# A change to a kernel

A Trainium2 kernel in raw Bass. Each change is traced through the code before it is run; then its result is given, and at the end why.

## The inputs

From the reference program:

~~~python
kernel_name = 'mk_adaln_d1_jaxref_r4_ee35c0'
~~~

The reference program's inputs, by name, type and shape:

~~~text
L0_attn_x: float32 [2, 2048, 256]
L0_attn_Wq: float32 [256, 1024]
L0_attn_Wk: float32 [256, 1024]
L0_attn_Wv: float32 [256, 1024]
L0_attn_Wo: float32 [1024, 256]
L0_ffn_g1: float32 [256]
L0_ffn_g2: float32 [256]
L0_ffn_Wq: float32 [256, 256]
L0_ffn_Wkc: float32 [64, 256]
L0_ffn_Wvc: float32 [64, 256]
L0_ffn_Wo: float32 [256, 256]
L0_ffn_Wr: float32 [8, 256]
L0_ffn_expert_bias: float32 [8]
L0_ffn_sW1: float32 [256, 256]
L0_ffn_sW2: float32 [256, 256]
L0_ffn_sW3: float32 [256, 256]
L0_ffn_eW1: float32 [8, 256, 256]
L0_ffn_eW2: float32 [8, 256, 256]
L0_ffn_eW3: float32 [8, 256, 256]
L0_c: float32 [2, 256]
L0_wmod: float32 [256, 1536]
~~~

## The kernel

This version passes the check below. Parts that the changes do not touch are left out, as marked.

~~~python
from contextlib import ExitStack
import concourse.bass as bass
from concourse import mybir
ALU = mybir.AluOpType
ACT = mybir.ActivationFunctionType
AX = mybir.AxisListType
F32 = mybir.dt.float32
F32R = mybir.dt.float32r
BF16 = mybir.dt.bfloat16
P = 128
D = 256
KD = D // P
NB = 2
SEQ = 2048
# ... lines 15 to 23 left out
DH = 64
WIN = 64
HP = H1 // 2
# ... lines 27 to 29 left out
H2 = 4
KT = SEQ // P
NE = 8
# ... lines 33 to 93 left out
def floor_gate(nc, dve, gate, size, s_g):
    nc.vector.tensor_scalar(size, gate, -1.0, 0.25, ALU.mult, ALU.max).then_inc(s_g, 1)
# ... lines 96 to 98 left out
    nc.vector.tensor_scalar(gate, gate, 0.0, 2.0, ALU.is_ge, ALU.mult).then_inc(s_g, 1)
# ... lines 100 to 102 left out
    nc.vector.tensor_tensor(gate, gate, size, ALU.mult).then_inc(s_g, 1)
def n_of(rows):
    return NB * len(rows)
def newton_rsqrt(nc, dve, root, var, scratch, wait, done):
    nc.vector.tensor_tensor(scratch, root, root, ALU.mult).then_inc(done, 1)
    wait(1)
    nc.vector.scalar_tensor_tensor(out=scratch, in0=var, scalar=-0.5, in1=scratch, op0=ALU.mult, op1=ALU.mult).then_inc(done, 1)
    wait(2)
    nc.vector.scalar_tensor_tensor(out=root, in0=scratch, scalar=1.5, in1=root, op0=ALU.add, op1=ALU.mult).then_inc(done, 1)
    wait(3)
def windowed_attention(nc, sems, A, x1):
    with ExitStack() as ctx:
        sb = lambda n, s, d: ctx.enter_context(nc.sbuf_tensor("wa_" + n, s, d))
        bank = lambda n: ctx.enter_context(nc.psum_tensor("wa_" + n, [P, 512], F32))
        wqkv = [sb(f"wqkv{s}", [P, KD, 3 * H1 * DH], F32R) for s in ("hi", "lo")]
        wo = [sb(f"wo{s}", [P, H1, D], F32R) for s in ("hi", "lo")]
        ident = sb("ident", [P, P], F32)
# ... lines 120 to 122 left out
        with ExitStack() as c2:
# ... lines 124 to 149 left out
            def _(act):
                mscalar(act)
                for i, (src, (hi, lo)) in enumerate(parts):
                    act.wait_ge(s_w, 16 * (i + 1 if i < 4 else 6 + 2 * (i - 4)))
                    nc.scalar.copy(hi, src).then_inc(s_hi, 1)
# ... lines 155 to 167 left out
            def _(pool):
                nc.gpsimd.memset(ident[:], 0.0).then_inc(s_id, 1)
# ... lines 170 to 195 left out
        RING = CT
        prob = sb("prob", [P, RING, 2, 2 * P], F32)
        nmax = sb("nmax", [P, RING, 2], F32)
        rsum = sb("rsum", [P, RING, 2], F32)
        rinv = sb("rinv", [P, RING, 2], F32)
        PTW = (CT + 1) * SW
        pT = [sb(f"pT{s}", [P, 2, PTW], F32R) for s in ("hi", "lo")]
        oT = [sb(f"oT{s}", [P, 2, CH], F32R) for s in ("hi", "lo")]
        b_q, b_k = bank("b_q"), bank("b_k")
        b_s = [bank("b_s0"), bank("b_s1")]
        b_t, b_o = bank("b_t"), bank("b_o")
# ... lines 207 to 209 left out
        S = {n: sems.take("wa_" + n) for n in names}
        PER = dict(x=16, xr=16, bn=CT, ag=CT, nwt=3, var=1, sd=1, rs=1, xn=CT, hm=CT, h=CT, hT=KD, hhi=KD, hlo=KD,
                   vp=2 * CT, vhi=2 * CT, vlo=2 * CT, vhalo=32, s=HP * CT, ttr=HP * CT, exp=HP * CT, rc=HP * CT,
                   pn=HP * CT, t=HP * CT, thi=HP * CT, tlo=HP * CT, pv=2 * HP, ohi=2 * HP, olo=2 * HP, wo=2 * HP,
# ... lines 214 to 219 left out
            def need(name, n, apart=False):
                eng.wait_ge(S[name], START + m * PER[name] + (n if following else max(n, 0)))
                if apart or eng is nc.sync:
                    eng.sem_inc(S["carrier"], 1)
# ... lines 224 to 239 left out
        def _(sp):
# ... lines 241 to 243 left out
            def value_halo(nxt, half):
                nxt("pv", 8 * half - 8)
                nxt("vhalo", 16 * half)
                sp.dma_start(v_st[WIN:P, 0, 8 * half:8 * half + 8, :].bitcast(F32),
                             v_st[WIN:P, CT, 8 * half:8 * half + 8, :].bitcast(F32)).then_inc(S["vhalo"], 16)
# ... lines 249 to 258 left out
            def first(nxt, m):
# ... lines 260 to 280 left out
        def _(pool):
# ... lines 282 to 285 left out
            nc.gpsimd.memset(prob[:, :, :, 0:WIN], 0.0).then_inc(S["init"], 1)
            nc.gpsimd.memset(mask0[:], 0.0).then_inc(S["init"], 1)
            def modulate(nxt, m, t):
                nxt("xn", t + 1, apart=True)
                nc.gpsimd.tensor_tensor(xa[:, t, :], xa[:, t, :], of_batch(m, 1), ALU.mult).then_inc(S["hm"], 1)
                nxt("hm", t + 1, apart=True)
                nc.gpsimd.tensor_tensor(xa[:, t, :], xa[:, t, :], of_batch(m, 0), ALU.add).then_inc(S["h"], 1)
            def first(nxt, m):
                for t in range(CT):
                    modulate(nxt, m, t)
            def body(need, nxt, g, m):
                for i in range(HP):
                    for t in range(CT):
# ... lines 299 to 303 left out
                        x.then_inc(S["pn"], 1)
# ... lines 305 to 310 left out
        def _(act):
            def exp(need, i, t):
                n = CT * i + t
                need("ttr", n + 1)
                for hd in range(2):
                    p = prob[:, n % RING, hd, WIN:]
                    x = nc.scalar.activation(p, p, ACT.Exp, bias=nmax[:, n % RING, hd:hd + 1], scale=-1.0,
                                             accum_out=rsum[:, n % RING, hd:hd + 1])
                x.then_inc(S["exp"], 1)
            def t_hi(need, i, t):
                need("t", CT * i + t + 1)
                need("pv", 2 * i)
                for a, e, at in pt_places(t):
                    x = nc.scalar.copy(pT[0][:, :, at:at + e - a],
                                       b_t[:, 0:2 * KW].rearrange("p (h n) -> p h n", h=2)[:, :, a:e])
                x.then_inc(S["thi"], 1)
            def q_hi(need, i):
# ... lines 328 to 330 left out
                nc.scalar.copy(q_st[0:64, 1, :], b_q[64:P, :]).then_inc(S["qhi"], 1)
            def k_hi(need, i):
# ... lines 333 to 336 left out
                nc.scalar.copy(kk[64:P, 0, 1, WIN:WIN + CH], b_k[64:P, :]).then_inc(S["khi"], 1)
            def o_hi(need, i, hd):
                need("pv", 2 * i + hd + 1)
                need("wo", 2 * (i - 1) + hd + 1)
                nc.scalar.copy(oT[0][:, hd, :], b_o[:]).then_inc(S["ohi"], 1)
# ... lines 342 to 344 left out
            def h_hi(nxt, k):
                nxt("hT", k + 1)
                nc.scalar.copy(hT[0][:, k, :], (b_k, b_q)[k][:]).then_inc(S["hhi"], 1)
            def v_hi(nxt, n):
                half, t = n // CT, n % CT
# ... lines 350 to 353 left out
            def first(nxt, m):
# ... lines 355 to 406 left out
        def _(dve):
            for w in range(2):
                nc.vector.memset(pT[w][:].bitcast(F32), 0.0).then_inc(S["init"], 1)
            dve.wait_ge(S["init"], INIT)
            def lo(out, psum, hi, sem=None):
                x = nc.vector.tensor_tensor(out, psum, hi.bitcast(F32), ALU.subtract)
                if sem:
                    x.then_inc(S[sem], 1)
# ... lines 415 to 424 left out
            def recip(need, i, t):
                n = CT * i + t
                need("exp", n + 1)
                nc.vector.reciprocal(rinv[:, n % RING, :], rsum[:, n % RING, :]).then_inc(S["rc"], 1)
            def t_lo(need, i, t):
                need("thi", CT * i + t + 1)
                pl = pt_places(t)
                for a, e, at in pl:
                    lo(pT[1][:, :, at:at + e - a], b_t[:, 0:2 * KW].rearrange("p (h n) -> p h n", h=2)[:, :, a:e],
                       pT[0][:, :, at:at + e - a], "tlo" if (a, e, at) == pl[-1] else None)
            def q_lo(need, i):
                need("qhi", i + 1)
                lo(q_st[64:P, 0, :], b_q[0:64, :], q_st[0:64, 0, :])
                lo(q_st[64:P, 1, :], b_q[64:P, :], q_st[0:64, 1, :], "qlo")
            def k_lo(need, i):
                need("khi", i + 1)
                lo(kk[0:64, 1, 0, WIN:WIN + CH], b_k[0:64, :], kk[0:64, 0, 0, WIN:WIN + CH])
                lo(kk[64:P, 1, 1, WIN:WIN + CH], b_k[64:P, :], kk[64:P, 0, 1, WIN:WIN + CH], "klo")
            def o_lo(need, i, hd):
                need("ohi", 2 * i + hd + 1)
                lo(oT[1][:, hd, :], b_o[:], oT[0][:, hd, :], "olo")
# ... lines 446 to 449 left out
            def variances(nxt):
                for t in range(CT):
                    nxt("bn", t + 1, apart=True)
# ... lines 453 to 460 left out
            def normalise(nxt):
                for t in range(CT):
                    nc.vector.tensor_scalar(xa[:, t, :], xa[:, t, :], mv[:, t, 0:1], rstd[:, t:t + 1],
                                            ALU.subtract, ALU.mult).then_inc(S["xn"], 1)
# ... lines 465 to 467 left out
            def v_lo(nxt, n):
                half, t = n // CT, n % CT
                nxt("vhi", n + 1)
                lo(v_st[:, t + 1, 8 * half:8 * half + 8, DH:P], (b_q, b_k)[n % 2][:].rearrange("p (h n) -> p h n", h=8),
                   v_st[:, t + 1, 8 * half:8 * half + 8, 0:DH], "vlo")
            def first(nxt, m):
# ... lines 474 to 476 left out
                normalise(nxt)
# ... lines 478 to 483 left out
            def body(need, nxt, g, m):
# ... lines 485 to 487 left out
                for i in range(HP + 1):
                    now, last = i < HP, i > 0
                    if last:
                        t_lo(need, i - 1, 0)
                        t_lo(need, i - 1, 1)
# ... lines 493 to 498 left out
                    if last:
                        t_lo(need, i - 1, 2)
# ... lines 501 to 506 left out
                    if last:
                        t_lo(need, i - 1, 3)
# ... lines 509 to 530 left out
                    if i == 3:
                        inverse_roots(nxt)
                        normalise(nxt)
# ... lines 534 to 541 left out
                for t in range(CT):
                    need("res2", t - 1)
                    nc.vector.tensor_tensor(gated[:, t % 2, :], b_wo[t // 2][:, D * (t % 2):D * (t % 2) + D],
                                            of_batch(g, 2), ALU.mult).then_inc(S["res1"], 1)
                    need("res1", t + 1)
                    nc.vector.tensor_tensor(xr[:, t, :], xr[:, t, :], gated[:, t % 2, :], ALU.add).then_inc(S["res2"], 1)
            chunks(dve, first, body)
        @block.tensor
        def _(pe):
# ... lines 551 to 557 left out
            def pq(need, i):
                need("qlo", i)
                project(b_q[:], P * i, need).then_inc(S["pq"], 1)
            def pk(need, i):
                need("klo", i)
                project(b_k[:], H1 * DH + P * i, need).then_inc(S["pk"], 1)
            def scores(need, i, t):
                n = CT * i + t
                if t == 0:
                    need("qlo", i + 1)
                    need("kdup", 32 * (i + 1))
                    need("krest", 16 * (i + 1))
                    need("klo", i + 1)
                need("ttr", n - 1)
                for hd in range(2):
                    for w in range(2):
                        x = nc.tensor.matmul(b_s[t % 2][:, SW * hd:SW * hd + SW], q_st[:, hd, P * t:P * t + P],
                                             kk[:, w, hd, P * t:P * t + SW], start=(w == 0), stop=(w == 1))
                x.then_inc(S["s"], 1)
            def transposes(need, i, t):
                n = CT * i + t
                need("pn", n + 1)
                need("tlo", n, apart=True)
                for hd in range(2):
                    p = prob[:, n % RING, hd, :]
                    nc.tensor.transpose(b_t[:, KW * hd:KW * hd + WIN], p[0:WIN, 0:P], ident[0:WIN, 0:WIN])
                    x = nc.tensor.transpose(b_t[:, KW * hd + WIN:KW * hd + KW], p[:, P:], ident[:])
                x.then_inc(S["t"], 1)
            def pv(need, i, hd):
                need("tlo", CT * (i + 1))
                need("olo", 2 * i + hd)
                for j in range(CT + 1):
                    for w in range(2):
                        x = nc.tensor.matmul(b_o[:, BLOCK_AT[j]:BLOCK_AT[j] + SW], v_st[:, j, 2 * i + hd, :],
                                             pT[w][:, hd, SW * j:SW * j + SW], start=(j == 0 and w == 0),
                                             stop=(j == CT and w == 1), skip_group_check=True)
                x.then_inc(S["pv"], 1)
            def out_proj(need, i, hd, ts):
                need("olo", 2 * i + hd + 1)
                if i == 0 and hd == 0:
                    need("res2", 0)
                for t in ts:
                    for n, (a, e) in enumerate(SPLIT3):
                        first = i == 0 and hd == 0 and n == 0
                        x = nc.tensor.matmul(b_wo[t // 2][:, D * (t % 2):D * (t % 2) + D], oT[a][:, hd, P * t:P * t + P],
                                             wo[e][:, 2 * i + hd, :], start=(first and t % 2 == 0),
# ... lines 604 to 606 left out
            def h_transposes(nxt, k):
                nxt("h", CT)
                nxt("klo", 0)
                nxt("qlo", 0)
                for t in range(CT):
                    x = nc.tensor.transpose((b_k, b_q)[k][:, P * t:P * t + P], xa[:, t, P * k:P * k + P], ident[:])
                x.then_inc(S["hT"], 1)
            def values(nxt, n):
                half, t = n // CT, n % CT
                nxt("hlo", KD)
                nxt("vlo", n - 1)
                for x_part, (a, e) in enumerate(SPLIT3):
                    for k in range(KD):
                        x = nc.tensor.matmul((b_q, b_k)[n % 2][:], hT[a][:, k, P * t:P * t + P],
                                             wqkv[e][:, k, 2 * H1 * DH + 512 * half:2 * H1 * DH + 512 * half + 512],
                                             start=(x_part == 0 and k == 0), stop=(x_part == 2 and k == KD - 1))
                x.then_inc(S["vp"], 1)
            def first(nxt, m):
# ... lines 625 to 628 left out
                nxt("vlo", 2 * CT)
                pk(nxt, 0)
                pq(nxt, 0)
            def body(need, nxt, g, m):
                for i in range(HP + 1):
# ... lines 634 to 640 left out
                    if now:
                        scores(need, i, 0)
                        scores(need, i, 1)
# ... lines 644 to 650 left out
                    if now:
                        scores(need, i, 2)
# ... lines 653 to 658 left out
                    if now:
                        scores(need, i, 3)
# ... lines 661 to 664 left out
                    if last:
                        pv(need, i - 1, 0)
# ... lines 667 to 672 left out
                    if last:
                        pv(need, i - 1, 1)
# ... lines 675 to 680 left out
                nxt("vlo", 2 * CT)
# ... lines 682 to 684 left out
            chunks(pe, first, body)
SPLIT3 = ((0, 0), (0, 1), (1, 0))
def split_weights(nc, sems, name, sources):
# ... lines 688 to 690 left out
        for drams, raw, hi, lo in sources:
            for dram, at in drams:
                sp.dma_start(at, dram).then_inc(s_w, 16)
    def scalar(act):
        act.wait_ge(s_w, 16 * loads)
        for drams, raw, hi, lo in sources:
            nc.scalar.copy(hi, raw).then_inc(s_hi, 1)
    def vector(dve):
        for i, (drams, raw, hi, lo) in enumerate(sources):
# ... lines 700 to 702 left out
def make_ident(nc, pool, ident, s_id):
    nc.gpsimd.memset(ident[:], 0.0).then_inc(s_id, 1)
    pool.wait_ge(s_id, 1)
    nc.gpsimd.affine_select(out=ident[:], in_=ident[:], compare_op=ALU.not_equal, fill=1.0, base=0,
                            pattern=[[-1, P]], channel_multiplier=1).then_inc(s_id, 1)
def latent_attention(nc, sems, A, x1, x2):
    with ExitStack() as ctx:
# ... lines 710 to 714 left out
        ident = sb("ident", [P, P], F32)
        bc = sb("bc", [P, 2, NB, D], F32)
        g1 = sb("g1", [P, D], F32)
        with ExitStack() as c2:
# ... lines 719 to 750 left out
            def _(pool):
                make_ident(nc, pool, ident, s_id)
# ... lines 753 to 765 left out
        v_st = sb("v_st", [P, KT, P], F32R)
        q_now = sb("q_now", [P, H2, P], F32R)
        prob = sb("prob", [P, H2, SEQ], F32)
        HALF = SEQ // 2
        mx = sb("mx", [P, H2, 2], F32)
        nmax = sb("nmax", [P, H2], F32)
        rsum = sb("rsum", [P, H2, 2], F32)
        rtot = sb("rtot", [P, H2], F32)
        rinv = sb("rinv", [P, H2], F32)
        pT = [sb(f"pT{s}", [P, KT, 2, P], F32R) for s in ("hi", "lo")]
        oT = [sb(f"oT{s}", [P, H2, P], F32R) for s in ("hi", "lo")]
        b_s = ctx.enter_context(nc.psum_tensor("la_b_s", [P, 4, 512], F32))
        b_t = [ctx.enter_context(nc.psum_tensor(f"la_b_t{i}", [P, 512], F32)) for i in range(2)]
        b_o = ctx.enter_context(nc.psum_tensor("la_b_o", [P, 512], F32))
        b_y = ctx.enter_context(nc.psum_tensor("la_b_y", [P, 512], F32))
# ... lines 781 to 787 stand in the diff
        def phases(eng, prep, tile, drain):
            with eng.Fori(0, NB) as b:
                def tiles_need(name, n, apart=False):
                    if name in PREP:
                        eng.wait_ge(S[name], START + b * (NC * PREP[name]) + (NC * PREP[name] if n is None else max(n, 0)))
                    else:
                        eng.wait_ge(S[name], START + b * (NT * TILE[name]) + max(n, 0))
                    if apart or eng is nc.sync:
                        eng.sem_inc(S["carrier"], 1)
                with eng.Fori(0, NC) as c:
                    def need(name, n, apart=False):
                        g = b * NC + c
                        if name in PREP:
                            eng.wait_ge(S[name], START + g * PREP[name] + max(n, 0))
                        else:
                            eng.wait_ge(S[name], START + b * (NT * TILE[name]))
                        if apart or eng is nc.sync:
                            eng.sem_inc(S["carrier"], 1)
                    prep(need, b, c)
                tile(lambda name, n, apart=False: tiles_need(name, n, apart), b, 0, True)
                with eng.Fori(1, NT) as n:
                    def later(name, k, apart=False):
                        if name in PREP:
                            eng.wait_ge(S[name], START + (b + 1) * (NC * PREP[name]))
                        else:
                            eng.wait_ge(S[name], START + (b * NT + n) * TILE[name] + k)
                        if apart or eng is nc.sync:
                            eng.sem_inc(S["carrier"], 1)
                    tile(later, b, n, False)
                drain(lambda name, k, apart=False: tiles_need(name, NT * TILE[name] + k, apart), b)
        @block.sync
        def _(sp):
            def prep(need, b, c):
                need("nT", 0)
                sp.dma_start(xa[:], x1[:, bass.ds((b * NC + c) * CT, CT), :]).then_inc(S["x"], 16)
            phases(sp, prep, lambda *a: None, lambda *a: None)
        @block.gpsimd
        def _(pool):
            def prep(need, b, c):
                for t in range(CT):
                    for j, (was, now) in zip((1, 0), (("xn", "hm"), ("hm", "h"))):
                        need(was, t + 1, apart=True)
                        nc.gpsimd.tensor_tensor(xa[:, t, :], xa[:, t, :], bc[:, j, bass.ds(b, 1), :].rearrange("p o d -> p (o d)"),
                                                ALU.mult if j else ALU.add).then_inc(S[now], 1)
                for t in range(CT):
                    need("nr", t + 1, apart=True)
                    nc.gpsimd.tensor_tensor(xa[:, t, :], xa[:, t, :], g1[:], ALU.mult).then_inc(S["nx"], 1)
            def tile(need, b, n, first):
                for h in range(H2):
                    if first:
# ... lines 838 to 848 stand in the diff
                need("var", 1)
                nc.scalar.activation(rstd[:], var[:], ACT.Sqrt).then_inc(S["sd"], 1)
                need("ms", 1)
                nc.scalar.activation(rrms[:], ms[:], ACT.Sqrt).then_inc(S["sd2"], 1)
                for k in range(KD):
                    need("nT", k + 1)
                    nc.scalar.copy(nxT[0][:, k, :], b_t[k][:]).then_inc(S["nhi"], 1)
                for h in range(H2):
                    need("qp", h + 1)
                    nc.scalar.activation(q_st[:, h, bass.ds(c * CH, CH)], b_s[:, h, :], ACT.Copy,
                                         scale=float(DH) ** -0.5).then_inc(S["qhi"], 1)
                need("kp", 1)
                nc.scalar.copy(kk[0][:, bass.ds(c * CH, CH)], b_t[0][:]).then_inc(S["khi"], 1)
                for j in range(2):
# ... lines 863 to 903 stand in the diff
            def lo(out, psum, hi):
                return nc.vector.tensor_tensor(out, psum, hi.bitcast(F32), ALU.subtract)
            def prep(need, b, c):
                need("x", 16)
                for t in range(CT):
                    nc.vector.bn_stats(stats[:, t, :], xa[:, t, :]).then_inc(S["bn"], 1)
                for t in range(CT):
                    need("bn", t + 1, apart=True)
                    nc.vector.bn_aggr(mv[:, t, :], stats[:, t, :]).then_inc(S["ag"], 1)
                need("ag", CT)
                nc.vector.tensor_scalar(var[:], mv[:, :, 1], EPS_LN, None, ALU.add).then_inc(S["var"], 1)
# ... lines 915 to 918 left out
                for t in range(CT):
                    nc.vector.tensor_scalar(xa[:, t, :], xa[:, t, :], mv[:, t, 0:1], rstd[:, t:t + 1],
                                            ALU.subtract, ALU.mult).then_inc(S["xn"], 1)
                need("h", CT)
                nc.vector.tensor_copy(x2[:, bass.ds((b * NC + c) * CT, CT), :], xa[:]).then_inc(S["keep"], 1)
                for t in range(CT):
                    need("h", t + 1, apart=True)
                    if t:
                        need("sq", t, apart=True)
                    nc.vector.tensor_tensor_reduce(square[:], xa[:, t, :], xa[:, t, :], 1.0, 0.0, ALU.mult, ALU.add,
                                                   ms[:, t:t + 1]).then_inc(S["sq"], 1)
                need("sq", CT)
                nc.vector.tensor_scalar(ms[:], ms[:], 1.0 / D, EPS_RMS, ALU.mult, ALU.add).then_inc(S["ms"], 1)
# ... lines 932 to 936 left out
                for t in range(CT):
                    nc.vector.tensor_scalar(xa[:, t, :], xa[:, t, :], rrms[:, t:t + 1], None,
                                            ALU.mult).then_inc(S["nr"], 1)
                for k in range(KD):
                    need("nhi", k + 1)
                    lo(nxT[1][:, k, :], b_t[k][:], nxT[0][:, k, :]).then_inc(S["nlo"], 1)
                for h in range(H2):
                    need("qhi", h + 1)
                    q = q_st[DH:P, h, bass.ds(c * CH, CH)]
                    nc.vector.scalar_tensor_tensor(out=q, in0=b_s[DH:P, h, :], scalar=float(DH) ** -0.5,
                                                   in1=q.bitcast(F32), op0=ALU.mult, op1=ALU.subtract).then_inc(S["qlo"], 1)
                need("khi", 1)
                lo(kk[1][:, bass.ds(c * CH, CH)], b_t[0][:], kk[0][:, bass.ds(c * CH, CH)]).then_inc(S["klo"], 1)
                for j in range(2):
# ... lines 951 to 961 stand in the diff
                need("exp", 2 * m + 2)
# ... lines 963 to 973 stand in the diff
                   oT[0][:, 2 * k:2 * k + 2, :]).then_inc(S["olo"], 1)
            def add_y(need, b, n):
                need("y", 0)
                at = x2[:, bass.ds(b * NT + n, 1), :].rearrange("p o d -> p (o d)")
# ... lines 978 to 997 stand in the diff
        def _(pe):
            def product(out, left, right):
                for n, (a, e) in enumerate(SPLIT3):
                    for k in range(KD):
                        x = nc.tensor.matmul(out, left(a, k), right(e, k), start=(n == 0 and k == 0),
                                             stop=(n == 2 and k == KD - 1), skip_group_check=True)
                return x
            def prep(need, b, c):
                need("olo", 0)
                need("tlo", 0)
                need("vlo", 0)
                need("klo", 0)
                for k in range(KD):
                    need("nx", CT)
                    for t in range(CT):
                        x = nc.tensor.transpose(b_t[k][:, P * t:P * t + P], xa[:, t, P * k:P * k + P], ident[:])
                    x.then_inc(S["nT"], 1)
                need("nlo", KD)
                need("exp", 0)
                need("qlo", 0)
                for h in range(H2):
                    product(b_s[:, h, :], lambda a, k: wq[a][:, k, h, :], lambda e, k: nxT[e][:, k, :]).then_inc(S["qp"], 1)
                product(b_t[0][:], lambda a, k: wk[a][:, k, :], lambda e, k: nxT[e][:, k, :]).then_inc(S["kp"], 1)
                for j in range(2):
                    for i in range(2):
                        t = 2 * j + i
                        for n, (a, e) in enumerate(SPLIT3):
                            for k in range(KD):
                                x = nc.tensor.matmul((b_t[1], b_o)[j][:, D * i:D * i + D], nxT[a][:, k, P * t:P * t + P],
# ... lines 1027 to 1058 stand in the diff
                x.then_inc(S["pv"], 1)
            def out_proj(need):
                need("olo", 0)
                need("res", -1)
                for h in range(H2):
                    for n, (a, e) in enumerate(SPLIT3):
                        x = nc.tensor.matmul(b_y[:, 0:D], oT[a][:, h, :], wo[e][:, h, :], start=(h == 0 and n == 0),
                                             stop=(h == H2 - 1 and n == 2))
# ... lines 1067 to 1085 stand in the diff
    NX = NE + 1
    TT = TOK // P
    with ExitStack() as ctx:
        sb = lambda n, s, d: ctx.enter_context(nc.sbuf_tensor("ex_" + n, s, d))
        bc = sb("bc", [P, 1, NB, D], F32)
        gate_size = sb("gate_size", [P, NB, D], F32)
        ident = sb("ident", [P, P], F32)
        g2 = sb("g2", [P, D], F32)
        bias = sb("bias", [P, NE], F32)
        rank = sb("rank", [P, NE], F32)
        wr = [sb(f"wr{s}", [P, KD, P], F32R) for s in ("hi", "lo")]
        with ExitStack() as c2:
# ... lines 1098 to 1104 left out
            def _(sp):
# ... lines 1106 to 1108 left out
                sp.dma_start(bias[:], A["bias"].to_broadcast([P, NE])).then_inc(s_in, 16)
# ... lines 1110 to 1124 left out
            def _(pool):
                make_ident(nc, pool, ident, s_id)
# ... lines 1127 to 1132 left out
        with ExitStack() as c2:
# ... lines 1134 to 1154 left out
            def chunks(eng, body):
                with eng.Fori(0, NG) as g:
                    def need(name, n, apart=False):
                        eng.wait_ge(S[name], START + g * PER[name] + max(n, 0))
                        if apart:
                            eng.sem_inc(S["carrier"], 1)
# ... lines 1161 to 1163 left out
            def _(act):
                def body(need, g):
                    need("ms", 0)
                    for t in range(CT):
# ... lines 1168 to 1170 left out
                        nc.scalar.activation(square[:], at, ACT.Square, accum_out=ss[:, t:t + 1]).then_inc(S["sq"], 1)
                    need("ms", 1)
                    nc.scalar.activation(rrms[:], ms[:], ACT.Sqrt).then_inc(S["sd"], 1)
                    for k in range(KD):
                        need("xT", k + 1)
                        nc.scalar.copy(xfT[0][:, k, bass.ds(g * CH, CH)], b_x[k][:]).then_inc(S["xhi"], 1)
                    need("lg", 1)
                    need("lt", 0)
                    nc.scalar.copy(lgT[:], b_l[:]).then_inc(S["lgc"], 1)
                chunks(act, body)
                for j in range(2):
                    act.wait_ge(s_step, (2, 17)[j])
                    a = (lg2[:].rearrange("p t e -> p (t e)"), top[2][:])[j]
                    nc.scalar.activation(a, a, ACT.Exp).then_inc(s_exp, 1)
            @block.gpsimd
            def _(pool):
                nc.gpsimd.memset(comb[:, :, NE:NX], 1.0).then_inc(S["one"], 1)
                def body(need, g):
                    for t in range(CT):
                        need("nr", t + 1, apart=True)
                        nc.gpsimd.tensor_tensor(xa[:, t, :], xa[:, t, :], g2[:], ALU.mult).then_inc(S["nx"], 1)
# ... lines 1192 to 1194 left out
            def _(dve):
                def body(need, g):
                    need("sq", CT)
                    nc.vector.tensor_scalar(ms[:], ss[:], 1.0 / D, EPS_RMS, ALU.mult, ALU.add).then_inc(S["ms"], 1)
# ... lines 1199 to 1203 left out
                    for t in range(CT):
                        at = x2[:, bass.ds(g * CT + t, 1), :].rearrange("p o d -> p (o d)")
                        nc.vector.tensor_scalar(xa[:, t, :], at, rrms[:, t:t + 1], None, ALU.mult).then_inc(S["nr"], 1)
# ... lines 1207 to 1211 left out
                    nc.vector.tensor_tensor(lg[:, bass.ds(g * CT, CT), :], b_r[:].rearrange("p (t n) -> p t n", t=CT)[:, :, 0:NE],
                                            bias[:].rearrange("p (o e) -> p o e", o=1).to_broadcast([P, CT, NE]),
# ... lines 1214 to 1222 left out
                step(v.tensor_reduce(top[0][:], lg[:], AX.X, ALU.max))
                step(v.tensor_tensor(lg2[:], lg[:], wide(top[0][:]), ALU.subtract))
                dve.wait_ge(s_exp, 1)
                step(v.tensor_reduce(top[0][:], lg2[:], AX.X, ALU.add))
                step(v.reciprocal(top[0][:], top[0][:]))
                step(v.tensor_tensor(lg[:], lg2[:], wide(top[0][:]), ALU.mult))
                for i in range(2):
                    step(v.tensor_reduce(top[i][:], lg[:], AX.X, ALU.max))
                    step(v.tensor_tensor(pick[i][:], lg[:], wide(top[i][:]), ALU.is_equal))
                    step(v.tensor_tensor(pick[i][:], pick[i][:],
                                         rank[:].rearrange("p (o e) -> p o e", o=1).to_broadcast([P, TT, NE]), ALU.mult))
                    step(v.tensor_reduce(top[4][:], pick[i][:], AX.X, ALU.max))
                    step(v.tensor_tensor(pick[i][:], pick[i][:], wide(top[4][:]), ALU.is_equal))
                    if i == 0:
                        step(v.scalar_tensor_tensor(out=lg[:], in0=pick[0][:], scalar=-4.0, in1=lg[:], op0=ALU.mult, op1=ALU.add))
# ... lines 1238 to 1242 left out
                step(v.tensor_tensor(top[2][:], top[2][:], top[3][:], ALU.mult))
                for i in range(2):
                    step(v.tensor_tensor(pick[i][:], pick[i][:], wide(top[3 - i][:]), ALU.mult))
                step(v.tensor_tensor(comb[:, :, 0:NE], pick[0][:], pick[1][:], ALU.add))
            @block.tensor
            def _(pe):
                def body(need, g):
                    need("nx", CT)
                    need("xlo", 0)
                    for k in range(KD):
                        for t in range(CT):
                            x = nc.tensor.transpose(b_x[k][:, P * t:P * t + P], xa[:, t, P * k:P * k + P], ident[:])
# ... lines 1255 to 1264 left out
                    for t in range(CT):
                        x = nc.tensor.transpose(b_r[:, P * t:P * t + P], lgT[:, P * t:P * t + P], ident[:])
# ... lines 1267 to 1281 left out
        S = {n: sems.take("ex_" + n) for n in [*STEP, *LOAD, *LAST, "carrier"]}
        begin_counts(nc, [S[n] for n in (*STEP, *LOAD, *LAST)])
        block = ctx.enter_context(nc.Block())
        def run(eng, load, begin, step, last):
            def needs(order, s):
                def need(name, n, apart=False):
                    value = s * STEP[name] + n if name in STEP else order * LOAD[name] + n
                    if isinstance(value, int) and value <= 0:
                        return
                    eng.wait_ge(S[name], START + value)
                    if apart or eng is nc.sync:
                        eng.sem_inc(S["carrier"], 1)
# ... lines 1294 to 1311 left out
            with eng.Fori(1, NE // 2) as pair:
                expert(1 + 2 * pair, 0, 2 * pair, 2 * pair - 1, 2 * pair + 1)
                expert(2 + 2 * pair, 1, 2 * pair + 1, 2 * pair, 2 * pair + 2)
# ... lines 1315 to 1317 left out
        def _(sp):
# ... lines 1319 to 1322 left out
            run(sp, load, nothing, nothing, nothing)
# ... lines 1324 to 1333 left out
        def _(act):
            def load(need, w, which):
                need("w", 16)
                need("y", -2 * CT)
                nc.scalar.copy(w13[w][0][:], raw[:, 0:2 * KD, :]).then_inc(S["whi"], 1)
                nc.scalar.copy(w2[w][0][:], raw[:, 2 * KD:3 * KD, :]).then_inc(S["whi"], 1)
            def step(need, w, number, g, par):
# ... lines 1341 to 1345 left out
                for f in range(KF):
                    need("hm", f + 1)
                    nc.scalar.copy(hT[par][0][:, f, :], hid[:, f, :]).then_inc(S["hhi"], 1)
            run(act, load, nothing, step, nothing)
        @block.gpsimd
        def _(pool):
            def step(need, w, number, g, par):
                for f in range(KF):
                    need("hhi", f + 1, apart=True)
                    nc.gpsimd.tensor_tensor(hT[par][1][:, f, :], hid[:, f, :], hT[par][0][:, f, :].bitcast(F32),
                                            ALU.subtract).then_inc(S["hlo"], 1)
            run(pool, nothing, nothing, step, nothing)
        @block.vector
        def _(dve):
# ... lines 1360 to 1364 left out
            def step(need, w, number, g, par):
                for f in range(KF):
# ... lines 1367 to 1369 left out
                    nc.vector.tensor_tensor(hid[:, f, :], b_u[f][:], act_f[:, f, :], ALU.mult).then_inc(S["hm"], 1)
            def last(need, w, number, g, par):
                for t in range(CT):
# ... lines 1373 to 1375 left out
                    nc.vector.scalar_tensor_tensor(out=at, in0=b_y[t][:, 0:D], scalar=c, in1=at, op0=ALU.mult,
                                                   op1=ALU.add).then_inc(S["acc"], 1)
            run(dve, load, nothing, step, last)
            with dve.Fori(0, NB) as b:
                with dve.Fori(0, NG // NB) as c:
# ... lines 1381 to 1383 left out
                    for t in range(CT):
                        at = x2[:, bass.ds(g * CT + t, 1), :].rearrange("p o d -> p (o d)")
                        nc.vector.tensor_tensor(at, at, bc[:, 0, bass.ds(b, 1), :].rearrange("p o d -> p (o d)"),
                                                ALU.mult).then_inc(S["fg"], 1)
# ... lines 1388 to 1390 left out
        def _(pe):
# ... lines 1392 to 1412 left out
            run(pe, nothing, begin, step, last)
# ... lines 1414 to 1462 left out
~~~

## The check

Each version is built for the chip and then run in the instruction-level simulator with its race detector on. The run must end, and the outputs must be finite and agree with the reference within bounds. A version can fail by a data race, a semaphore race, a deadlock, NaN or inf, wrong values, a read of memory that it has not written, or a refusal by the build. The simulator fills memory that was never written with NaN and refuses most reads of bytes that still belong to an earlier tile. The race detector takes semaphore waits and drains, with what follows from them, as order. Queue order serves between TensorE's matmuls and transposes, except in the row-tile case below; on another engine it does not order a compute instruction's write after an earlier compute instruction's read, whatever the distance. It also counts as data races, when nothing orders them, two engines on one PSUM bank and 32-partition quadrant, reads included; two matmuls from different row tiles of one tiling mode into one bank and quadrant; and two Pool instructions in which different Q7 cores both read or both write the same 16 partitions, the cores being counted from each operand's start partition. A wait on an engine's compute instruction covers its earlier compute instructions. Most reads of SBUF or PSUM bytes last written under another tensor's name are refused, padding included.

## Change 1, to the kernel above

~~~diff
--- before.py
+++ after.py
@@ -781,7 +781,7 @@
         PREP = dict(x=16, bn=CT, ag=CT, nwt=3, var=1, sd=1, rs=1, xn=CT, hm=CT, h=CT, keep=1, sq=CT, ms=1, sd2=1, rs2=1, nwt2=3, nr=CT,
                     nx=CT, nT=KD, nhi=KD, nlo=KD, qp=H2, qhi=H2, qlo=H2, kp=1, khi=1, klo=1, vp=2, vhi=2, vlo=2)
         TILE = dict(qn=H2, s=2 * H2, mxp=2 * H2, mxt=H2, nm=H2, exp=2 * H2, rt=H2, rc=H2, pn=H2, t=4 * H2, thi=4 * H2,
-                    tlo=4 * H2, pv=2, ohi=2, olo=2, y=1, res=1)
+                    tlo=4 * H2, pv=8, ohi=2, olo=2, y=1, res=1)
         S = {n: sems.take("la_" + n) for n in [*PREP, *TILE, "carrier"]}
         begin_counts(nc, [S[n] for n in (*PREP, *TILE)])
         block = ctx.enter_context(nc.Block())
@@ -838,11 +838,13 @@
                         need("qlo", None, apart=True)
                     need("s", 2 * (h - H2) + 2, apart=True)
                     nc.gpsimd.tensor_copy(q_now[:, h, :], q_st[:, h, bass.ds(n * P, P)]).then_inc(S["qn"], 1)
-                for h in range(H2):
-                    need("rc", h + 1, apart=True)
-                    p = prob[:, h, :]
-                    nc.gpsimd.tensor_scalar(p, p, rinv[:, h:h + 1], 1.0, ALU.mult, ALU.mult).then_inc(S["pn"], 1)
-            phases(pool, prep, tile, lambda *a: None)
+                for m in range(0 if first else -1, H2 - 1):
+                    normalise(need, m, m % H2)
+            def normalise(need, m, h):
+                need("rc", m + 1, apart=True)
+                p = prob[:, h, :]
+                nc.gpsimd.tensor_scalar(p, p, rinv[:, h:h + 1], 1.0, ALU.mult, ALU.mult).then_inc(S["pn"], 1)
+            phases(pool, prep, tile, lambda need, b: normalise(need, -1, H2 - 1))
         @block.scalar
         def _(act):
             def prep(need, b, c):
@@ -863,41 +865,43 @@
                     need("vp", j + 1)
                     nc.scalar.copy(v_st[:, bass.ds(c * CT + 2 * j, 2), 0:DH],
                                    (b_t[1], b_o)[j][:].rearrange("p (t n) -> p t n", t=2)[:, :, 0:DH]).then_inc(S["vhi"], 1)
-            def t_hi(need, m, h):
-                for j in range(4):
-                    need("t", 4 * m + j + 1)
-                    need("pv", m // 2)
-                    nc.scalar.copy(pT[0][:, 4 * j:4 * j + 4, h % 2, :],
-                                   b_t[j % 2][:].rearrange("p (k n) -> p k n", k=4)).then_inc(S["thi"], 1)
+            def t_hi(need, m, h, j):
+                need("t", 4 * m + j + 1)
+                need("pv", 4 * (m // 2 - 1) + j + 1)
+                nc.scalar.copy(pT[0][:, 4 * j:4 * j + 4, h % 2, :],
+                               b_t[j % 2][:].rearrange("p (k n) -> p k n", k=4)).then_inc(S["thi"], 1)
             def o_hi(need, pair, k):
-                need("pv", pair + 1)
+                need("pv", 4 * pair + 4)
                 need("y", pair // 2)
                 nc.scalar.copy(oT[0][:, 2 * k:2 * k + 2, :],
                                b_o[:, 0:2 * P].rearrange("p (h n) -> p h n", h=2)).then_inc(S["ohi"], 1)
-            def slot(need, m, h, run):
-                if run:
-                    need("pn", m - H2 + 1 if m >= H2 else m - H2 + 1)
+            def exp(need, m, h, j):
+                if j == 0:
                     need("t", 4 * (m - H2) + 4)
-                    for j in range(2):
-                        if j == 0:
-                            need("nm", m + 1)
-                        nc.scalar.activation(prob[:, h, HALF * j:HALF * j + HALF],
-                                             b_s[:, 2 * j:2 * j + 2, :].rearrange("p a n -> p (a n)"), ACT.Exp,
-                                             bias=nmax[:, h:h + 1], scale=1.0,
-                                             accum_out=rsum[:, h, j:j + 1]).then_inc(S["exp"], 1)
+                    need("nm", m + 1)
+                nc.scalar.activation(prob[:, h, HALF * j:HALF * j + HALF],
+                                     b_s[:, 2 * j:2 * j + 2, :].rearrange("p a n -> p (a n)"), ACT.Exp,
+                                     bias=nmax[:, h:h + 1], scale=1.0, accum_out=rsum[:, h, j:j + 1]).then_inc(S["exp"], 1)
             def tile(need, b, n, first):
                 for m in range(H2):
-                    slot(need, m, m, True)
-                    if m % 2 == 0 and (m >= 4 or not first):
+                    evacuate = m >= 2 or not first
+                    h = (m - 2) % H2
+                    if evacuate:
+                        for j in range(3):
+                            t_hi(need, m - 2, h, j)
+                    exp(need, m, m, 0)
+                    if m % 2 == 0 and not first:
                         o_hi(need, (m - 4) // 2, ((m - 4) // 2) % 2)
-                    if m >= 2 or not first:
-                        t_hi(need, m - 2, (m - 2) % H2)
+                    if evacuate:
+                        t_hi(need, m - 2, h, 3)
+                    exp(need, m, m, 1)
             def drain(need, b):
-                for m in range(H2):
+                for m in range(0, H2):
+                    if m < 2:
+                        for j in range(4):
+                            t_hi(need, m - 2, (m - 2) % H2, j)
                     if m % 2 == 0:
                         o_hi(need, (m - 4) // 2, ((m - 4) // 2) % 2)
-                    if m < 2:
-                        t_hi(need, m - 2, (m - 2) % H2)
             phases(act, prep, tile, drain)
         @block.vector
         def _(dve):
@@ -951,11 +955,11 @@
                     need("vhi", j + 1)
                     lo(v_st[:, bass.ds(c * CT + 2 * j, 2), DH:P], (b_t[1], b_o)[j][:].rearrange("p (t n) -> p t n", t=2)[:, :, 0:DH],
                        v_st[:, bass.ds(c * CT + 2 * j, 2), 0:DH]).then_inc(S["vlo"], 1)
-            def maxes(need, m, h):
-                for j in range(2):
-                    need("s", 2 * m + j + 1)
-                    nc.vector.tensor_reduce(mx[:, h, j:j + 1], b_s[:, 2 * j:2 * j + 2, :].rearrange("p a n -> p (a n)"),
-                                            AX.X, ALU.max).then_inc(S["mxp"], 1)
+            def half_max(need, m, h, j):
+                need("s", 2 * m + j + 1)
+                nc.vector.tensor_reduce(mx[:, h, j:j + 1], b_s[:, 2 * j:2 * j + 2, :].rearrange("p a n -> p (a n)"),
+                                        AX.X, ALU.max).then_inc(S["mxp"], 1)
+            def full_max(need, m, h):
                 need("mxp", 2 * m + 2)
                 nc.vector.tensor_reduce(nmax[:, h:h + 1], mx[:, h, :], AX.X, ALU.max, negate=True).then_inc(S["nm"], 1)
             def sums(need, m, h):
@@ -963,11 +967,10 @@
                 nc.vector.tensor_reduce(rtot[:, h:h + 1], rsum[:, h, :], AX.X, ALU.add).then_inc(S["rt"], 1)
                 need("rt", m + 1)
                 nc.vector.reciprocal(rinv[:, h:h + 1], rtot[:, h:h + 1]).then_inc(S["rc"], 1)
-            def t_lo(need, m, h):
-                for j in range(4):
-                    need("thi", 4 * m + j + 1)
-                    lo(pT[1][:, 4 * j:4 * j + 4, h % 2, :], b_t[j % 2][:].rearrange("p (k n) -> p k n", k=4),
-                       pT[0][:, 4 * j:4 * j + 4, h % 2, :]).then_inc(S["tlo"], 1)
+            def t_lo(need, m, h, j):
+                need("thi", 4 * m + j + 1)
+                lo(pT[1][:, 4 * j:4 * j + 4, h % 2, :], b_t[j % 2][:].rearrange("p (k n) -> p k n", k=4),
+                   pT[0][:, 4 * j:4 * j + 4, h % 2, :]).then_inc(S["tlo"], 1)
             def o_lo(need, pair, k):
                 need("ohi", pair + 1)
                 lo(oT[1][:, 2 * k:2 * k + 2, :], b_o[:, 0:2 * P].rearrange("p (h n) -> p h n", h=2),
@@ -978,20 +981,33 @@
                 nc.vector.tensor_tensor(at, b_y[:, 0:D], at, ALU.add).then_inc(S["res"], 1)
             def tile(need, b, n, first):
                 for m in range(H2):
-                    maxes(need, m, m)
+                    evacuate = m >= 2 or not first
+                    h = (m - 2) % H2
+                    half_max(need, m, m, 0)
+                    if evacuate:
+                        t_lo(need, m - 2, h, 0)
+                    half_max(need, m, m, 1)
+                    full_max(need, m, m)
+                    if evacuate:
+                        t_lo(need, m - 2, h, 1)
+                    if m >= 1 or not first:
+                        sums(need, m - 1, (m - 1) % H2)
+                    if evacuate:
+                        t_lo(need, m - 2, h, 2)
                     if m % 2 == 0 and not first:
                         o_lo(need, (m - 4) // 2, ((m - 4) // 2) % 2)
-                    if m >= 2 or not first:
-                        t_lo(need, m - 2, (m - 2) % H2)
-                    sums(need, m, m)
+                    if evacuate:
+                        t_lo(need, m - 2, h, 3)
                     if m == 3 and not first:
                         add_y(need, b, n - 1)
             def drain(need, b):
+                sums(need, -1, H2 - 1)
                 for m in range(H2):
+                    if m < 2:
+                        for j in range(4):
+                            t_lo(need, m - 2, (m - 2) % H2, j)
                     if m % 2 == 0:
                         o_lo(need, (m - 4) // 2, ((m - 4) // 2) % 2)
-                    if m < 2:
-                        t_lo(need, m - 2, (m - 2) % H2)
                 add_y(need, b, NT - 1)
             phases(dve, prep, tile, drain)
         @block.tensor
@@ -1027,32 +1043,32 @@
                                                      wv[e][:, k, :], start=(i == 0 and n == 0 and k == 0),
                                                      stop=(n == 2 and k == KD - 1), skip_group_check=True)
                     x.then_inc(S["vp"], 1)
-            def scores(need, m, h, first):
-                need("qn", m + 1)
-                if first:
-                    need("klo", None)
-                    need("qlo", None)
-                need("exp", 2 * m)
-                for j in range(4):
+            def scores(need, m, h, half, first):
+                if half == 0:
+                    need("qn", m + 1)
+                    if first:
+                        need("klo", None)
+                        need("qlo", None)
+                need("exp", 2 * m - 1 + half)
+                for j in (2 * half, 2 * half + 1):
                     for w in range(2):
                         x = nc.tensor.matmul(b_s[:, j, :], q_now[:, h, :], kk[w][:, 512 * j:512 * j + 512],
                                              start=(w == 0), stop=(w == 1))
-                    if j % 2:
-                        x.then_inc(S["s"], 1)
-            def transposes(need, m, h, first):
-                need("pn", m + 1)
-                for j in range(4):
-                    need("tlo", 4 * m + j - 1)
-                    if first:
-                        need("vlo", None)
-                    for i in range(4):
-                        k = 4 * j + i
-                        x = nc.tensor.transpose(b_t[j % 2][:, P * i:P * i + P], prob[:, h, P * k:P * k + P], ident[:])
-                    x.then_inc(S["t"], 1)
-            def pv(need, pair):
-                need("tlo", 8 * pair + 8)
-                need("olo", pair)
-                for k in range(KT):
+                x.then_inc(S["s"], 1)
+            def transposes(need, m, h, j, first):
+                if j == 0:
+                    need("pn", m + 1)
+                need("tlo", 4 * m + j - 1)
+                if first:
+                    need("vlo", None)
+                for k in range(4 * j, 4 * j + 4):
+                    x = nc.tensor.transpose(b_t[j % 2][:, P * (k % 4):P * (k % 4) + P], prob[:, h, P * k:P * k + P], ident[:])
+                x.then_inc(S["t"], 1)
+            def pv(need, pair, j):
+                need("tlo", 8 * pair + 4 + j + 1)
+                if j == 0:
+                    need("olo", pair)
+                for k in range(4 * j, 4 * j + 4):
                     for w in range(2):
                         x = nc.tensor.matmul(b_o[:, 0:2 * P], v_st[:, k, :], pT[w][:, k, :, :].rearrange("p h n -> p (h n)"),
                                              start=(k == 0 and w == 0), stop=(k == KT - 1 and w == 1))
@@ -1067,19 +1083,40 @@
                 x.then_inc(S["y"], 1)
             def tile(need, b, n, first):
                 for m in range(H2):
-                    scores(need, m, m, first and m == 0)
-                    if m % 2 == 0 and not first:
-                        pv(need, (m - 4) // 2)
-                    if m >= 2 or not first:
-                        transposes(need, m - 2, (m - 2) % H2, first and m == 2)
+                    turn = m >= 2 or not first
+                    h = (m - 2) % H2
+                    even = m % 2 == 0
+                    scores(need, m, m, 0, first and m == 0)
+                    if even and not first:
+                        pv(need, (m - 4) // 2, 2)
+                    if turn:
+                        transposes(need, m - 2, h, 0, first and m == 2)
+                    scores(need, m, m, 1, False)
+                    if even and not first:
+                        pv(need, (m - 4) // 2, 3)
+                    if turn:
+                        transposes(need, m - 2, h, 1, False)
+                    if turn and not even:
+                        pv(need, (m - 3) // 2, 0)
                     if m == 3 and not first:
                         out_proj(need)
+                    if turn:
+                        transposes(need, m - 2, h, 2, False)
+                    if turn and not even:
+                        pv(need, (m - 3) // 2, 1)
+                    if turn:
+                        transposes(need, m - 2, h, 3, False)
             def drain(need, b):
-                for m in range(H2):
+                for m in range(3):
                     if m % 2 == 0:
-                        pv(need, (m - 4) // 2)
+                        pv(need, (m - 4) // 2, 2)
+                        pv(need, (m - 4) // 2, 3)
                     if m < 2:
-                        transposes(need, m - 2, (m - 2) % H2, False)
+                        for j in range(4):
+                            transposes(need, m - 2, m - 2 + H2, j, False)
+                    if m == 1:
+                        pv(need, -1, 0)
+                        pv(need, -1, 1)
                 out_proj(need)
             phases(pe, prep, tile, drain)
 def experts(nc, sems, A, x1, x2, out):
~~~

### Trace

1. The hunks, in order.
   - `TILE`: `pv` goes from 2 to 8 counts per tile.
   - Pool: `normalise(need, m, h)` is split out. It runs one head late, the last head of a tile falling in the next tile or the drain. It touches `prob`, `rinv`, `rc`, `pn`.
   - Act: `t_hi` works per chunk j and waits on `pv` per chunk, `o_hi` waits `4 * pair + 4`, and `exp` is split by half with its `pn` wait removed.
   - Dve: `half_max`, `full_max`, per-chunk `t_lo`, and `sums` one head late.
   - PE: `scores` by half, `transposes` and `pv` by chunk, with new tile and drain orders. Banks are `b_s` 0-3, `b_t` 0-1, `b_o`, `b_y`.

2. Does the `pv` count match 8? Each `pv` call ends in `x.then_inc(S["pv"], 1)`. A later tile issues (-2,2), (-2,3) at m=0, (-1,0), (-1,1) at m=1, (-1,2), (-1,3) at m=2 and (0,0), (0,1) at m=3, which is 8. The first tile issues only (0,0), (0,1), and the drain issues (-2,2), (-2,3), (-1,0) to (-1,3), together 8. The order is pair by pair and j rising, so pv(p,j) is count 4p+j+1 relative to the tile base.

3. Can a `pT` chunk be overwritten before its reader? `need("pv", 4 * (m // 2 - 1) + j + 1)`: for m=-2, j=0 this is -7, which is pv(-2,0), the previous pair's chunk 0. For m=0, j=2 it is -1, pv(-1,2). For m=-1, `m // 2` is -1, the same pair. The chunk in question is exactly the one waited for, and `t_lo` follows `thi`. In a first tile the value clamps to 0, where the batch base already contains the drained batch.

4. Does `pv` read finished data? It waits `8 * pair + 4 + j + 1`. Pair 0, j=0 gives 5, which is t_lo(1,0), and head 0's four chunks are 1 to 4. Each `tlo` follows its `thi`. `start` holds only for k=0, w=0. The interleaved PE work goes to `b_s`, `b_t` and `b_y`, so no `first_mm` clears `b_o`'s bits inside the group; the Trainium skill's PSUM page limits the clear to the written bank and quadrants.

5. Is `b_o` free for pv(p,0)? `need("olo", pair)` at j=0: at m=1 pair -1 waits for o_lo(-2), and at m=3 pair 0 waits for o_lo(-1). The copy `o_hi` precedes `o_lo`. `o_hi` waits `4 * pair + 4`, the last chunk. Its `y` wait is `pair // 2` = -1 for both pairs, so the out_proj two tiles back has read `oT`. out_proj at m=3 waits `olo` 0, both pairs of the previous tile.

6. `b_s` halves: scores(m,0) waits `exp` 2m-1, which is exp(m-1,0), and scores(m,1) waits 2m. The maximum of that head was read before `nm`, on which exp waited. Banks 0,1 are written while exp(m-1,1) reads banks 2,3: different banks. `s` rises once per half, 8 per tile. half_max(m,j) waits 2m+j+1. In the first tile the half 0 call with m=0 waits for `klo` and `qlo`, and half 1 is behind it on PE.

7. `b_t`: transposes(m,j) wait `4 * m + j - 1`, the lo copy two chunks back, which sits on the same bank. The `vlo` wait is now only at (0,0) of the first tile. Are chunks 1 to 3 and pv(0,0) uncovered? They are later PE instructions, and PE has passed that wait already.

8. The removed `pn` wait in `exp`: `need("t", 4 * (m - H2) + 4)` stands for transposes of head m-4. Those passed `need("pn", m + 1)`, so the normalisation of the old contents is ordered through PE. exp(m,1) is behind the same wait.

9. Small tiles on Dve with delayed `sums`. `rsum[h]` is rewritten by exp(m), which waits `nm` m+1; Dve issued sums(m-4) at loop m-3, before that full_max. `nmax[h]` is rewritten by full_max(m), after sums(m-4) waited for both old exps. Is `mx[h]` protected against full_max(m-4)'s read on the same engine? half_max(m) waits `s`, scores waited exp(m-1), and that waited `nm`. `rtot` and `rinv` are rewritten after exp(m), which follows `t` and so `pn` and `rc` of head m-4. All are semaphore chains, not queue order.

10. Pool counts: the first tile normalises 0,1,2, later tiles -1,0,1,2, the drain -1. Total 4 per tile. In a later tile head -1 waits `rc` 0, all reciprocals of the previous tile. h = -1 % 4 = 3. Dve's sums(-1) uses `exp` 0 and `rt` 0, consistent after the last exp of the previous tile. `normalise` is bound before `phases` runs.

11. Is there a cycle in a steady trip? Take m=0 of tile n.
    - PE: scores(0,0) needs `qn` 1. Pool reaches it after normalise(2), released by sums(2) at Dve m=3 of the previous tile. `qn` for head 3 needs only the previous tile's scores(3,1).
    - PE: T(-2,0) needs `pn` of head 2, already released. scores(0,1) needs exp(-1,1), the end of the previous Act loop.
    - Act: t_hi 0,1,2 need T(-2,0..2). T(-2,2) needs t_lo(-2,0), which Dve issues before half_max(0,1).
    - Dve: full_max(0) needs only the two score halves, so exp(0,0) is released. o_hi(-2) needs pv(-2,3), issued before T(-2,1).
    - Dve: t_lo(-2,2), then o_lo after `ohi`, then t_lo 3 after t_hi 3. Act reaches both without needing later Dve work.

12. The same for m=1 and m=3. T(-1,0) needs normalise(-1), released by sums(-1) at Dve m=0. pv(-1,0) needs t_lo(-1,0), before half_max(1,1). pv(-1,1) needs t_lo(-1,1), after full_max(1), whose scores are already issued. At m=3, out_proj needs `olo` 0 from Dve m=2, and T(1,2) behind it is what t_hi(1,2) waits for; `res` -1 is a tile old. add_y at Dve m=3 waits `y` 0, which out_proj meets. m=2 mirrors m=0 with pair -1. No cycle.

13. Drain. PE: pv(-2,2), pv(-2,3), T(-2,0..3) with h=2, T(-1,0..3) with h=3, pv(-1,0..3), out_proj. Act: t_hi(-2), o_hi(-2), t_hi(-1), o_hi(-1). Dve: sums(-1), t_lo(-2), o_lo(-2), t_lo(-1), o_lo(-1), add_y. T(-1,0) needs tlo -5, t_lo(-2,2). pv(-1,0) needs olo -1, before t_lo(-1) in Dve order and not dependent on it. The T(-1) chunks precede pv(-1,0) on PE and need `tlo`, the first of them also `pn` 0. It ends with every `TILE` count that is waited on at NT times its constant, as the next batch's bases expect.

14. Operands: the shapes and engines of each instruction are as before. Chunk slices are `P * (k % 4)`, inside a 512-column bank. Negative offsets in later tiles start from n=1: the smallest is `tlo` 16-9=7 and `pv` 8-7=1, so none falls below START.

15. Weighing: no fault found. The riskiest new access is the per-chunk overwrite of `pT` while the previous pair's product is still running, and it is closed by `need("pv", 4 * (m // 2 - 1) + j + 1)`. The next is `exp` rewriting `prob` without the `pn` wait, closed by its `t` wait. The forecast is a pass.

Verdict before the run: it passes the check (chance of passing: 93 in 100).

### Result

The version passed the check.

## Why change 1 passed

A near version deadlocked:

~~~text
DeadlockException: Deadlock detected!
simulate(): machine quiescent with 6 timeline(s) still parked — deadlock:
  Core 0: PL waits for DVE, DVE waits for PE, PE waits for PL.
  The program has branches, so an instruction said to be still to come may never run.
  Core 0: PL is stuck at I-3805 (EventSemaphore, just before kernel.py:844): la_rc (Sem147) is 4 and must be >= 5. DVE I-4494 (Reciprocal, kernel.py:967) adds 1 on each pass of its loop, and DVE is stuck in that loop at I-4575; 7 more instructions would add to it.
[cut]
~~~

From that version to this one:

~~~diff
--- before.py
+++ after.py
@@ -839,9 +839,11 @@
                     need("s", 2 * (h - H2) + 2, apart=True)
                     nc.gpsimd.tensor_copy(q_now[:, h, :], q_st[:, h, bass.ds(n * P, P)]).then_inc(S["qn"], 1)
-                for h in range(H2):
-                    need("rc", h + 1, apart=True)
-                    p = prob[:, h, :]
-                    nc.gpsimd.tensor_scalar(p, p, rinv[:, h:h + 1], 1.0, ALU.mult, ALU.mult).then_inc(S["pn"], 1)
-            phases(pool, prep, tile, lambda *a: None)
+                for m in range(0 if first else -1, H2 - 1):
+                    normalise(need, m, m % H2)
+            def normalise(need, m, h):
+                need("rc", m + 1, apart=True)
+                p = prob[:, h, :]
+                nc.gpsimd.tensor_scalar(p, p, rinv[:, h:h + 1], 1.0, ALU.mult, ALU.mult).then_inc(S["pn"], 1)
+            phases(pool, prep, tile, lambda need, b: normalise(need, -1, H2 - 1))
         @block.scalar
         def _(act):
~~~

The easiest place to break is the loop between Pool, Vector and TensorE. `sums` now runs one head late: the last head's `sums(need, m - 1, ...)` comes in the next tile, after `half_max` and `full_max` of head 0. Those need that tile's `scores`, which wait `need("qn", m + 1)`, and Pool makes `qn`.

The line that keeps this open is `for m in range(0 if first else -1, H2 - 1)`. Pool normalises only heads 0 to 2 of its own tile, issues the next tile's `q_now` copies, and only then normalises head -1. The drain lambda supplies the last one.

The near version kept `for h in range(H2)` with `need("rc", h + 1, apart=True)`. In the first tile Vector makes three reciprocals, yet Pool asked for four before the next `qn`. The message fits: `la_rc` is 4 and must be at least 5, which is three made and four wanted if `START` is 1 (not printed). Pool waited for Vector, Vector for TensorE's scores, TensorE for Pool's `qn`; the message names the engines, and the last two semaphores are read from the code.

The rule comes from the code: an engine blocked in its own queue cannot reach the increment that frees it.

On a chip. No chip run of this version is shown, and a pass in the simulator leaves that open.

The trace in hindsight. Steps 10 and 11 decided it. Step 10 matched Pool's head -1 to Vector's late `sums`, and step 11 found `qn` behind `normalise(2)`, released by `sums(2)` in the previous tile.

Step 14 is false in "the smallest is `tlo` 16-9=7 and `pv` 8-7=1". At n=1 the `t` wait in `exp` has offset 4 * (0 - 4) + 4 = -12, giving 4, and `y` and `res` give 1 - 1 = 0. Still nothing falls below `START`, so its conclusion stands.

The other counts recompute: `pv` 8 per tile, `tlo` -9 and -5, `rc` 0 for head -1. The pass settles the cycle question and, in the simulator, the `pT` and `prob` overwrites. No step rested on left-out lines.

To carry over. When a producer's step is moved one iteration later on its engine, check that each consumer moves too, and walk the first-tile boundary to see whether a consumer's old wait sits ahead of the work the delayed producer now needs.
